# A change to a kernel

A Trainium2 kernel in raw Bass. Each change is traced through the code before it is run; then its result is given, and at the end why.

## The inputs

From the reference program:

~~~python
kernel_name = 'mk_flamingo_gated_d4_seqx_r4_3864b2'
~~~

The reference program's inputs, by name, type and shape:

~~~text
x: float32 [8, 256, 512]
ctx_2048: float32 [8, 256, 512]
g_xattn: float32 [4]
g_ffn: float32 [4]
L0_xattn_w: float32 [512]
L0_xattn_u: float32 [512]
L0_ffn_w_gate_up: float32 [2816, 512]
L0_ffn_w_down: float32 [512, 1408]
L0_ffn_norm_weight: float32 [512]
L1_xattn_Wq: float32 [512, 512]
L1_xattn_Wg: float32 [512, 512]
L1_xattn_bg: float32 [512]
L1_xattn_Wkv: float32 [1024, 512]
L1_xattn_Wo: float32 [512, 512]
L1_ffn_ln_gamma: float32 [512]
L1_ffn_ln_beta: float32 [512]
L1_ffn_spline_bases: float32 [64, 8, 16]
L1_ffn_spline_slopes: float32 [64, 8, 16]
L1_ffn_output_scale: float32 [64]
L2_xattn_time_decay: float32 [512]
L2_xattn_time_first: float32 [512]
L2_ffn_router_w: float32 [8, 512]
L2_ffn_down_w: float32 [8, 16, 512]
L2_ffn_up_w: float32 [8, 512, 16]
L3_xattn_decay: float32 []
L3_xattn_W_in: float32 [512, 512]
L3_xattn_b_in: float32 [512]
L3_xattn_W_out: float32 [512, 512]
L3_xattn_b_out: float32 [512]
L3_xattn_gamma: float32 [512]
L3_xattn_beta: float32 [512]
L3_ffn_Wq: float32 [512, 512]
L3_ffn_keys: float32 [4, 128, 2, 64]
L3_ffn_e_down: float32 [4096, 512]
L3_ffn_e_up: float32 [4096, 512]
~~~

## The kernel

This version passes the check below. Parts that the changes do not touch are left out, as marked.

~~~python
# ... lines 1 to 3 stand in the diff
ALU = mybir.AluOpType
ACT = mybir.ActivationFunctionType
F32 = mybir.dt.float32
BF16 = mybir.dt.bfloat16
F32R = mybir.dt.float32r
U32 = mybir.dt.uint32
AX = mybir.AxisListType
P = 128
B, T, D = 8, 256, 512
N = B * T
NT = N // P
DC = D // P
# ... lines 16 to 20 left out
NG = 5
CHUNKS = ((0, 3), (3, 7), (7, 11))
def here(i, h):
    return 2 * i + h + 3
def before(i, h):
    return 2 * i + h + 1
def both(i):
    return 2 * i + 4
class Phase:
    last = None
    def __init__(self, nc, name):
        self.nc, self.name, self.ctx, self.held = nc, name, ExitStack(), ExitStack()
        self.sems, self.before = [], Phase.last
    def sb(self, name, shape, dt=F32):
        return self.ctx.enter_context(self.nc.sbuf_tensor(f"{self.name}_{name}", shape, dt))
    def ps(self, name, shape, dt=F32):
        return self.ctx.enter_context(self.nc.psum_tensor(f"{self.name}_{name}", shape, dt))
    def sem(self, name):
        s = self.held.enter_context(self.nc.semaphore(f"{self.name}_{name}"))
        self.sems.append(s)
        return s
# ... lines 42 to 59 left out
        Phase.last = self
def count_from_two(eng, *sems):
    for s in sems:
        eng.sem_inc(s, 2)
# ... lines 64 to 73 left out
def rsqrt(dve, act_ask, act_said, asked, out, a, root, w, step, at):
    dve.wait_ge(step, at)
    dve.sem_inc(act_ask, 1)
# ... lines 77 to 87 left out
def row_chain(dve, stats, m, var, w1, w2, step, at):
    dve.tensor_tensor(w1, stats[:, :, 1], stats[:, :, 4], ALU.add).then_inc(step, 1)
    dve.tensor_tensor(w2, stats[:, :, 1], stats[:, :, 4], ALU.subtract).then_inc(step, 1)
# ... lines 91 to 98 left out
def wkv_phase(nc, R, A, name, gate, w_name, u_name, KV=None, rows_dram=None, raw=None, wu=None):
    ph = Phase(nc, name)
    first = KV is not None
# ... lines 102 to 107 stand in the diff
    root = w2 if first else ph.sb("root", [P, NT])
    w, u = wu or (ph.sb("w", [P, DC]), ph.sb("u", [P, DC]))
    a, eu, kb, lam, ntg = (ph.sb(n, [P, DC]) for n in ("a", "eu", "kb", "lam", "ntg"))
    V = [ph.sb(f"V{k}", [P, DC, T]) for k in range(3)]
    xn = [ph.sb(f"xn{h}", [P, TB, D]) for h in range(2)]
    ek = [ph.sb(f"ek{h}", [P, DC, T]) for h in range(2)]
    ev, p, q, den, s, r = (ph.sb(n, [P, DC, T]) for n in ("ev", "p", "q", "den", "s", "r"))
# ... lines 115 to 121 left out
    xn_ready, turned, ek_ready, ev_ready, q_ready, p_ready = (ph.sem(n) for n in ("xn", "turned", "ek", "ev", "q", "p"))
    den_ready, s_ready, p0_ready, ln_ready, r_ready = (ph.sem(n) for n in ("den", "s", "p0", "ln", "r"))
# ... lines 124 to 132 left out
    if first:
        g = ph.sb("g", [P, 8])
        W, LT, tio = ph.sb("W", [P, DC, 2 * D]), ph.sb("LT", [P, DC, T]), ph.sb("tio", [P, T])
        E = [ph.sb(f"E{h}", [P, DC, T]) for h in range(2)]
        se = [ph.sb(f"se{j}", [P, D]) for j in range(2)]
        sk = [[ph.sb(f"sk{h}{j}", [P, D]) for j in range(2)] for h in range(2)]
        sv = [[ph.sb(f"sv{h}{j}", [P, DC, P // HD, HD + 1]) for j in range(2)] for h in range(2)]
        kp_ps, vp_ps = [ph.ps(f"kp_ps{j}", [P, D]) for j in range(2)], ph.ps("vp_ps", [P, D])
        s_ps = ph.ps("s_ps", [P, 2, P // HD, HD + 1])
        x_in, g_in, W_in = [ph.sem(f"x_in{k}") for k in range(NG)], ph.sem("g_in"), [ph.sem(f"W_in{k}") for k in range(2)]
        wgu, wd, abs_sums = raw
        wd1 = wd[:, :, :].rearrange("p f n -> p (f n)")
        pieces = [(k, w[:, a:min(a + D, w.shape[1])]) for k, w in [(c, wgu[:, c, :]) for c in range(DC)] + [(DC, wd1)]
# ... lines 146 to 153 stand in the diff
        EB = A["L3_ffn_e_down"].shape[0]
        EU = EB // B
# ... lines 156 to 161 left out
    def _(sp):
        ctxT = A["ctxT"].rearrange("(c p) n -> p c n", p=P)
        def load_v(b):
            sp.dma_start(V[b % 3][:, :, :], ctxT[:, :, b * T:(b + 1) * T]).then_inc(v_in[b % 3], 16)
# ... lines 166 to 333 left out
    def _(act):
        def roots(k):
            sl = slice(k * GT, (k + 1) * GT)
# ... lines 337 to 339 left out
            act.activation(rstd[:, sl], root[:, sl], ACT.Exp, scale=-0.5).then_inc(rooted, 1)
        def normalise(b):
# ... lines 342 to 345 left out
            for j in range(TB):
                t = TB * b + j
                last = act.activation(xn[b % 2][:, j, :], X[:, t, :], ACT.Identity, bias=nm[:, t:t + 1], scale=rstd[:, t:t + 1])
            last.then_inc(xn_ready, 1)
        def weigh(b):
            h = b % 2
            if b >= 2:
                act.wait_ge(q_ready, b - 1)
                act.wait_ge(ev_ready, b - 1)
# ... lines 355 to 363 stand in the diff
                    last = act.activation(ek[h][:, c, :], k_ps[b % KS][:, c, :], ACT.Exp, bias=kb[:, c:c + 1])
                last.then_inc(ek_ready, 1)
        def first_column(b):
            act.wait_ge(v_in[b % 3], 16 * (b // 3 + 1))
            if b:
                act.wait_ge(s_ready, b)
            act.activation(p[:, :, 0:1], V[b % 3][:, :, 0:1], ACT.Copy).then_inc(p0_ready, 1)
        def invert(b):
            act.wait_ge(den_ready, b + 1)
# ... lines 373 to 376 left out
            act.activation(r[:, :, :], den[:, :, :], ACT.Ln).then_inc(ln_ready, 1)
            act.wait_ge(ln_ready, b + 1)
            act.activation(r[:, :, :], r[:, :, :], ACT.Exp, scale=-1.0).then_inc(r_ready, 1)
        def keep_x(b):
            for j in range(TB):
                t = TB * b + j
                act.wait_ge(yT_ready, t + 1)
                whole = y_ps[j][:, :, :].rearrange("p c n -> p (c n)")
                if b < B - 1:
                    act.activation(X[:, t, :], whole, ACT.Copy, accum_out=rowsum[:, t:t + 1]).then_inc(x_ready, 1)
                else:
                    act.activation(X[:, t, :], whole, ACT.Copy).then_inc(x_ready, 1)
# ... lines 389 to 426 left out
        if first:
            act.wait_ge(g_in, 32)
            act.activation(tg[:, :], g[:, :], ACT.Tanh).then_inc(gated, 1)
        act.preload_act_table_set("natural_log_exp_and_others")
        if first:
# ... lines 432 to 435 left out
            act.activation(a[:, :], w[:, :], ACT.Exp).then_inc(w_ready, 1)
        else:
            act.activation(w[:, :], w[:, :], ACT.Exp).then_inc(w_min, 1)
            act.wait_ge(w_min, 1)
            act.activation(a[:, :], w[:, :], ACT.Exp, scale=-1.0).then_inc(w_ready, 1)
            act.wait_ge(u_ready, 2)
            act.activation(eu[:, :], u[:, :], ACT.Exp).then_inc(w_ready, 1)
            roots(0)
            normalise(0)
            normalise(1)
# ... lines 446 to 451 stand in the diff
            roots(1)
        for i in range(B):
            if i + 1 < B and (i or not first):
                weigh(i + 1)
# ... lines 456 to 496 left out
    def _(pool):
        if first:
# ... lines 499 to 501 left out
            pool.affine_select(out=ident[:, :], in_=ident[:, :], compare_op=ALU.not_equal, fill=1.0, base=0,
                               pattern=[[-1, P]], channel_multiplier=1).then_inc(zeroed, 1)
# ... lines 504 to 509 left out
        if own:
            pool.memset(part[:, :], 1.0 / D).then_inc(part_made, 1)
            pool.wait_ge(part_made, 1)
            for b in range(B if first else B - 1):
                pool.wait_ge(x_ready, TB * (b + 1))
                ts = slice(TB * b, TB * (b + 1))
                pool.tensor_tensor(stats[:, ts, 1:5:3], rowsum[:, ts].unsqueeze(2).to_broadcast([P, TB, 2]),
                                   part[:, 0:1].unsqueeze(2).to_broadcast([P, TB, 2]), ALU.mult).then_inc(mean_ready, 1)
    @block.vector
    def _(dve):
        def row_group(k, n):
# ... lines 521 to 530 left out
            dve.sem_inc(var_ready, 1)
# ... lines 532 to 540 left out
                dve.memset(stats[:, sl, 5:6], 0.0)
            return n + 3
        def make_keys(b):
# ... lines 544 to 555 stand in the diff
            if b:
                dve.wait_ge(s_ready, b)
                dve.wait_ge(p_ready, b)
            dve.tensor_tensor(ev[:, :, :], ek[b % 2][:, :, :], V[b % 3][:, :, :], ALU.mult).then_inc(ev_ready, 1)
        def sums(b):
            if b:
                dve.wait_ge(den_ready, b)
            for c in range(DC):
                last = dve.tensor_tensor_scan(q[:, c, 1:T], a[:, c:c + 1].to_broadcast([P, T - 1]), ek[b % 2][:, c, 0:T - 1],
                                              0.0, ALU.mult, ALU.add)
            last.then_inc(q_ready, 1)
            if not first:
# ... lines 568 to 570 left out
                for c in range(DC):
                    last = dve.scalar_tensor_tensor(den[:, c, :], ek[b % 2][:, c, :], eu[:, c:c + 1], q[:, c, :], ALU.mult, ALU.add)
                last.then_inc(den_ready, 1)
            dve.wait_ge(ev_ready, b + 1)
            if b:
                dve.wait_ge(s_ready, b)
# ... lines 577 to 580 left out
        def ratio(b):
            h = b % 2
            if first:
                dve.wait_ge(q_ready, b + 1)
# ... lines 585 to 593 stand in the diff
                dve.wait_ge(m_ready, b)
            if first:
                dve.wait_ge(EV_ready, b + 1)
                dve.tensor_tensor(s[:, :, :], E[h][:, :, :], p[:, :, :], ALU.add).then_inc(s_ready, 1)
            else:
                for c in range(DC):
                    last = dve.scalar_tensor_tensor(s[:, c, :], ev[:, c, :], eu[:, c:c + 1], p[:, c, :], ALU.mult, ALU.add)
                last.then_inc(s_ready, 1)
        def invert(b):
            dve.wait_ge(r_ready, b + 1)
            dve.tensor_tensor(den[:, :, :], den[:, :, :], r[:, :, :], ALU.mult).then_inc(t_ready, 1)
            dve.wait_ge(s_ready, b + 1)
# ... lines 606 to 610 left out
            dve.scalar_tensor_tensor(y[:, :, :], den[:, :, :], -2.0, y[:, :, :], ALU.add, ALU.mult).then_inc(y_ready, 1)
# ... lines 612 to 628 left out
        at = 0
        if first:
            dve.memset(kb[:, :], -SHIFT).then_inc(u_ready, 2)
# ... lines 632 to 639 left out
                last = dve.tensor_scalar(LT[:, c, :], tio[:, :], lam[:, c:c + 1], -1.0, ALU.mult, ALU.mult)
            last.then_inc(step, 1)
            dve.wait_ge(zeroed, 2)
# ... lines 643 to 648 stand in the diff
            dve.wait_ge(made, 1)
            dve.tensor_scalar(kb[:, :], kb[:, :], -1.0, 19.0, ALU.mult, ALU.add).then_inc(u_ready, 1)
            dve.tensor_scalar(u[:, :], u[:, :], 83.0, None, ALU.min).then_inc(u_ready, 1)
# ... lines 652 to 657 left out
        if first:
            at = row_group(1, at)
            dve.wait_ge(gated, 1)
            dve.tensor_scalar(ntg[:, 0:1], tg[:, gate:gate + 1], -1.0, None, ALU.mult).then_inc(step, 1)
            at += 1
        for i in range(B):
            if first and 0 < i < B - 1:
                make_keys(i + 1)
            sums(i)
# ... lines 667 to 685 left out
def ternary_phase(nc, R, A, wgu_q, holes, unit, wgu, wd, sums):
    ph = Phase(nc, "ternary")
# ... lines 688 to 692 left out
    scaled, rounded, clipped, kept, done = (ph.sem(n) for n in ("scaled", "rounded", "clipped", "kept", "done"))
# ... lines 694 to 748 left out
def bitnet_phase(nc, R, A, wgu_q, wd_q, unit, hq, Wh, Wl, Wr, bg, gate):
    ph = Phase(nc, "L0f")
# ... lines 751 to 758 left out
    def two(n, shape, dt=F32):
# ... lines 760 to 897 left out
        def at(a, n, k=None):
# ... lines 899 to 925 left out
        def at(a, n, k=None):
# ... lines 927 to 1038 left out
def linear_attention_phase(nc, R, A, KV, Wh, Wl, bg, gate, room):
    ph = Phase(nc, "L1x")
    X, ident, tg, stats = R["X"], R["ident"], R["tg"], R["stats"]
    EPS, HD = 1e-6, 32
# ... lines 1043 to 1048 left out
    def two(n, shape, dt=F32):
# ... lines 1050 to 1058 left out
    step, lnv_ready, rooted, nm_ready, var_ready, cleared = (ph.sem(n) for n in ("step", "lnv", "rooted", "nm", "var", "cleared"))
# ... lines 1060 to 1135 left out
    def _(act):
# ... lines 1137 to 1151 left out
        def sums(s):
# ... lines 1153 to 1257 left out
def linker(eng, sem, at=0):
# ... lines 1259 to 1265 left out
def spline_phase(nc, R, A, gate, mean, tw, tu):
    ph = Phase(nc, "L1f")
    X, ident, ones, tg, stats = R["X"], R["ident"], R["ones"], R["tg"], R["stats"]
    NTL, NCL, SL, GR = 64, 8, 8, 16
    NP = NT // 2
# ... lines 1271 to 1284 left out
    cio, tio, kio = ph.sb("cio", [P, NCL]), ph.sb("tio", [P, NCL, SL]), ph.sb("kio", [P, GR])
# ... lines 1286 to 1298 left out
    row_in, sl_in, tab_in, io_made = ph.sem("row_in"), ph.sem("sl_in"), ph.sem("tab_in"), ph.sem("io_made")
    step, chain, asked, rooted = ph.sem("step"), ph.sem("chain"), ph.sem("asked"), ph.sem("rooted")
    nm_ready, own_made, sigs_ready, xn_ready, x_turned, sgT_ready, scored = (
        ph.sem(n) for n in ("nm", "own", "sigs", "xn", "x_turned", "sgT", "scored"))
# ... lines 1303 to 1314 left out
    kept, wsel_made, summed, copied, turned, turned_back, mixed, mixed_back, proj = (
        ph.sem(n) for n in ("kept", "wsel", "summed", "copied", "turned", "turned_back", "mixed", "mixed_back", "proj"))
# ... lines 1317 to 1339 left out
    def _(pool):
# ... lines 1341 to 1345 left out
        pool.affine_select(out=own[:, :, :], in_=own[:, :, :], compare_op=ALU.is_ge, fill=0.0, base=0,
                           pattern=[[P, DC], [-SL, NTL]], channel_multiplier=1).then_inc(own_made, 1)
        pool.wait_ge(own_made, 2)
        pool.affine_select(out=own[:, :, :], in_=own[:, :, :], compare_op=ALU.is_ge, fill=0.0, base=SL - 1,
                           pattern=[[-P, DC], [SL, NTL]], channel_multiplier=-1).then_inc(own_made, 1)
# ... lines 1351 to 1598 left out
def experts_phase(nc, R, A, gate, late_gate, mean, Wq, Kd, gamma, beta, pr, sel):
    ph = Phase(nc, "L2f")
    X, ident, tg, stats = R["X"], R["ident"], R["tg"], R["stats"]
    E, I = 8, 16
    EI = E * I
    NP = NT // 2
# ... lines 1605 to 1609 left out
    def two(n, shape):
# ... lines 1611 to 1637 left out
    def _(pool):
# ... lines 1639 to 1642 left out
        pool.affine_select(out=sel[:, :, :], in_=sel[:, :, :], compare_op=ALU.not_equal, fill=1.0, base=0,
                           pattern=[[-1, B], [0, P]], channel_multiplier=1).then_inc(sel_made, 1)
# ... lines 1645 to 1715 left out
    def _(dve):
# ... lines 1717 to 1757 left out
        def weigh(i):
            for h in range(2):
                t = 2 * i + h
                dve.wait_ge(a_turned, before(i, h))
                dve.tensor_tensor(a[h][:, :].rearrange("p (e k) -> p e k", k=I),
                                  H[:, bass.ds(t, 1), :].rearrange("p t (e k) -> p (t e) k", k=I),
                                  WT[:, bass.ds(t, 1), :].rearrange("p a b -> p (a b)").unsqueeze(2).to_broadcast([P, E, I]),
                                  ALU.mult).then_inc(a_ready, 1)
# ... lines 1766 to 1780 left out
def decay_phase(nc, R, gamma, beta, pr, sel, Wq, Kd, queries, sims, row):
    ph = Phase(nc, "L3x")
    X, stats = R["X"], R["stats"]
    HT, EARLY, HD, AT = NT // 2, 4, 4, NT - 3
    ident = R["ident"]
    m, var, rstd, root, w1, w2, mid, nmid, sq, rowsum = (
        ph.sb(n, [P, NT]) for n in ("m", "var", "rstd", "root", "w1", "w2", "mid", "nmid", "sq", "rowsum"))
# ... lines 1788 to 1797 left out
    hroot_ready, row_ready, xn_ready, turned, xT_ready, q_ready, qT_ready, s_ready, sims_ready = (
        ph.sem(n) for n in ("hroot", "row", "xn", "turned", "xT", "q", "qT", "s", "sims"))
    mid_ready, y_ready, sq_ready, root_ready, z_ready, xb_ready, x_ready, mean_ready, st_ready = (
        ph.sem(n) for n in ("mid", "y", "sq", "root", "z", "xb", "x", "mean", "st"))
# ... lines 1802 to 1891 left out
    def _(dve):
# ... lines 1893 to 1969 left out
        dve.wait_ge(s_ready, 2)
        dve.tensor_copy(sims[:, 1, :, :], s_ps[1]).then_inc(sims_ready, 1)
    ph.end()
def route_phase(nc, R, A, name, xT_dram, first, second, idx, wts, stat, gate, Wq, Kd, xT, sims, row):
    ph = Phase(nc, name)
    X, ident, stats = R["X"], R["ident"], R["stats"]
    NP = NT // 2
    HD, NK, KB = 4, 128, 8
    S = HD * KB
    E1 = A["L3_ffn_e_down"].shape[0]
    NQ, TG = 3, NT - NG
    tg = R["tg"]
    EARLY = 4
# ... lines 1983 to 1985 left out
    def two(n, shape, dt=F32):
        return [ph.sb(f"{n}{h}", shape, dt) for h in range(2)]
    xn, qT = two("xn", [P, D]), two("qT", [P, HD, P])
    best, at = two("best", [P, 2 * HD, KB]), two("at", [P, 2 * HD, KB], U32)
# ... lines 1990 to 1998 stand in the diff
    s_ps = [ph.ps(f"s_ps{h}", [P, 2 * HD, NK]) for h in range(2)]
    nm_ready, zeroed, io_made = ph.sem("nm"), ph.sem("zeroed"), ph.sem("io")
    step, chain, asked, rooted, xT_out, found, masked, keys_kept = ph.sem("step"), ph.sem("chain"), ph.sem("asked"), ph.sem("rooted"), ph.sem("xT_out"), ph.sem("found"), ph.sem("masked"), ph.sem("keys_kept")
    xn_ready, turned, xT_ready, q_ready, qT_ready, s_ready, sims_ready = (ph.pair_sem(n) for n in ("xn", "turned", "xT", "q", "qT", "s", "sims"))
    best_ready, at_ready, sums_ready, fin_ready, pk_ready, kept = (ph.pair_sem(n) for n in ("best", "at", "sums", "fin", "pk", "kept"))
# ... lines 2004 to 2006 left out
    def _(sp):
        for q, (a, b) in enumerate(CHUNKS):
            sp.wait_ge(xT_ready, b + 2)
            sp.dma_start(xT_dram[q][:, :, 0:(b - a) * P], xT[:, :, a * P:b * P]).then_inc(xT_out, 16)
# ... lines 2011 to 2034 stand in the diff
            pe.sem_inc(s, 4)
        def pair(i, *regroup):
            for h in range(2):
                pe.wait_ge(xn_ready, here(i, h))
                pe.wait_ge(xT_ready, before(i, h))
# ... lines 2040 to 2042 left out
            for h in range(2):
                pe.wait_ge(xT_ready, here(i, h))
                pe.wait_ge(qT_ready, before(i, h))
                for n in range(HD):
# ... lines 2047 to 2052 left out
            for h in range(2):
                pe.wait_ge(qT_ready, here(i, h))
                pe.wait_ge(sims_ready, before(i, h))
                for n in range(HD):
                    last = pe.matmul(s_ps[h][:, 2 * n:2 * n + 2, :], lhsT=qT[h][:, n, :], rhs=Kd[:, n, :], start=True, stop=True)
                last.then_inc(s_ready, 1)
        with pe.Fori(1, TG // 2) as i:
            pair(i, True, True)
        for i in range(TG // 2, NP):
            pair(i, 2 * i < TG, False)
        ph.tidy(pe)
    @block.scalar
# ... lines 2065 to 2072 stand in the diff
                           at[h][:, :, :].rearrange("p (n two) k -> p n two k", two=2), ACT.Copy).then_inc(places_kept, 1)
        def pair(i, more):
            for h in range(2):
                t = 2 * i + h
                act.wait_ge(turned, here(i, h))
                act.activation(xT[:, :, bass.ds(t * P, P)], t_ps[h][:, :, :], ACT.Copy).then_inc(xT_ready, 1)
# ... lines 2079 to 2081 left out
            for h in range(2):
                act.wait_ge(q_ready, here(i, h))
                act.wait_ge(s_ready, before(i, h))
                act.activation(qT[h][:, :, :], q_ps[h][:, :, :], ACT.Copy).then_inc(qT_ready, 1)
            for h in range(2):
                act.wait_ge(s_ready, here(i, h))
                act.wait_ge(at_ready, before(i, h))
# ... lines 2089 to 2094 stand in the diff
        act.activation(root[:, EARLY:], var[:, EARLY:], ACT.Sqrt).then_inc(rooted, 1)
        act.wait_ge(nm_ready, 1)
        for i in range(1, NP - 1):
            pair(i, True)
        pair(NP - 1, False)
# ... lines 2100 to 2108 stand in the diff
        dve.tensor_scalar(var[:, late], var[:, late], LN_EPS, None, ALU.add).then_inc(step, 1)
        n = rsqrt(dve, asked, rooted, 1, rstd[:, late], var[:, late], root[:, late], w1[:, late], step, n + 1)
# ... lines 2111 to 2118 stand in the diff
                dve.tensor_reduce(r[:, bass.ds(2 * i, 2), :].rearrange("p t s -> p (t s)"), M2[:, j, :, :], AX.X, ALU.add).then_inc(keys_kept, 1)
# ... lines 2120 to 2138 stand in the diff
                    last = dve.max_index(out=at[h][:, n, :], in_max=best[h][:, n, :], in_values=sims[h][:, n, :])
                last.then_inc(at_ready, 1)
            if masks:
                keep_keys(i - 1)
            for h in range(2):
                dve.wait_ge(sums_ready, here(i, h))
                dve.wait_ge(at_ready, here(i, h))
                for n in range(HD):
                    last = dve.max(out=FW[:, 2 * i + h, n * KB:(n + 1) * KB], in_=sums[h][:, n, :, :].rearrange("p a b -> p (a b)"))
                last.then_inc(fin_ready, 1)
            for h in range(2):
                t = 2 * i + h
                dve.wait_ge(fin_ready, here(i, h))
# ... lines 2152 to 2160 stand in the diff
            choose(i, True)
        link = linker(dve, chain)
        dve.wait_ge(pk_ready, 2 * NP + 2)
        link(dve.tensor_scalar(FW[:, :, :], FW[:, :, :], 0.0, None, ALU.max))
        link(dve.transpose(first[:, 1, :], FW[:, :, :].rearrange("p t s -> p (t s)")))
        dve.wait_ge(found, FS * (NP - 1) + 4)
        for j in range(2):
            mask(j)
# ... lines 2169 to 2173 left out
        link(dve.tensor_scalar(M[:, :], PH[:, :, :].rearrange("p t s -> p (t s)"), float(E1), float(NK - 1), ALU.is_ge, ALU.mult))
        link(dve.tensor_tensor(PK[:, :, :].rearrange("p t s -> p (t s)"), PK[:, :, :].rearrange("p t s -> p (t s)"), M[:, :], ALU.max))
# ... lines 2176 to 2178 left out
        for r, dst in ((PH, first[:, 0, :]), (PK, M[:, :])):
# ... lines 2180 to 2182 left out
def retrieve_phase(nc, R, A, name, xT_dram, rows_dram, first, second, idx, wts, stat, gate, out):
    ph = Phase(nc, name)
    X, tg = R["X"], R["tg"]
    NQ, CH = 3, 512
    TG, S, SG, LAG, ND = NT - NG, 32, 8, 12, 5
# ... lines 2188 to 2190 left out
    EB = A["L3_ffn_e_down"].shape[0]
    NP = EB // 2
    GR = CH // 4 // EB
    NO = TG * P // (4 * GR)
    N0 = tiles[0] * P // (4 * GR)
    def two(n, shape, dt=F32):
        return [ph.sb(f"{n}{h}", shape, dt) for h in range(2)]
    TS = 4 * GR
    G = ph.sb("G", [P, EB, CH // TS, TS])
    xc, xh, xl = ph.sb("xc", [P, DC, CH]), ph.sb("xh", [P, DC, CH], F32R), ph.sb("xl", [P, DC, CH], F32R)
    ed, edh, edl = two("ed", [P, DC, P]), two("edh", [P, DC, P], F32R), two("edl", [P, DC, P], F32R)
    eu, euh, eul = two("eu", [P, D]), two("euh", [P, D], F32R), two("eul", [P, D], F32R)
    at, ath, atl = two("at", [P, CH]), two("ath", [P, CH], F32R), two("atl", [P, CH], F32R)
    oh2, oh1 = two("oh2", [P, GR, P]), two("oh1", [P, 2 * GR, P])
    cmp1 = two("cmp1", [P, 2 * GR, EB])
    one = ph.sb("one", [P, 1])
# ... lines 2207 to 2213 left out
    io_made, zeroed = ph.sem("io"), ph.sem("zeroed")
    ed_in, eu_in, xc_in = [ph.sem(f"ed_in{h}") for h in range(2)], [ph.sem(f"eu_in{h}") for h in range(2)], ph.sem("xc_in")
    xh_ready, xl_ready = ph.sem("xh"), ph.sem("xl")
# ... lines 2217 to 2223 stand in the diff
    pairs_in = {}
    u = 0
# ... lines 2226 to 2232 left out
    def _(sp):
        def load_down(n, h):
            sp.wait_ge(edl_ready, n + 1)
            sp.dma_start(ed[h][:, :, :], A["L3_ffn_e_down"][bass.ds(n % EB, 1)].rearrange("e p c k -> p (e c) k")).then_inc(ed_in[h], 16)
        def load_up(n, h):
            sp.wait_ge(eul_ready, n + 1)
            sp.dma_start(eu[h][:, :], A["L3_ffn_e_up"][bass.ds(n % EB, 1)].rearrange("e p c -> p (e c)")).then_inc(eu_in[h], 16)
# ... lines 2240 to 2243 left out
        with sp.Fori(1, NQ * NP) as i:
# ... lines 2245 to 2253 left out
    def _(pool):
# ... lines 2255 to 2259 left out
        pool.iota(io[:, :], pattern=[[1, P]], base=0, channel_multiplier=0, allow_small_or_imprecise_dtypes=True).then_inc(io_made, 1)
        for h in range(2):
# ... lines 2262 to 2267 stand in the diff
            gather(up_rows, gu, gu_in, added, j)
        for q in range(NQ):
# ... lines 2270 to 2281 left out
        pool.wait_ge(added, NU - S)
# ... lines 2283 to 2285 left out
        pool.wait_ge(stored, 16 * (NQ + 1))
    @block.tensor
# ... lines 2288 to 2297 stand in the diff
            last.then_inc(g_ready, 1)
        def begin(q):
# ... lines 2300 to 2321 left out
        def turn(n, q, more, m, b, first=False, last=False):
# ... lines 2323 to 2325 left out
            if more:
                weigh(n + N0, 0, m, b)
            add_up(n, 0, q)
            if more:
                weigh(n + 1 + N0, 1, m, b)
            if not last:
                hidden(n + 2, 0, q)
            add_up(n + 1, 1, q, last)
# ... lines 2334 to 2345 stand in the diff
                    turn(n + 4 * k + 2 * d, q, more, m + 2 * k + d, (m + d) % 2)
            turn(n + 2 * NP - 2, q, more, m + NP - 1, (m + NP - 1) % 2, last=True)
    @block.scalar
    def _(act):
        count_from_two(act, edh_ready, euh_ready, sl_ready, ath_ready, G_ready)
        def down_high(n, h):
            act.wait_ge(ed_in[h], 16 * (n // 2) + 16)
            act.wait_ge(h_ready, n + 1)
            act.activation(edh[h][:, :, :], ed[h][:, :, :], ACT.Copy).then_inc(edh_ready, 1)
        def up_high(n, h):
            act.wait_ge(eu_in[h], 16 * (n // 2) + 16)
            act.wait_ge(used, n + 1)
            act.activation(euh[h][:, :], eu[h][:, :], ACT.Copy).then_inc(euh_ready, 1)
# ... lines 2359 to 2362 left out
        def high(n, h, cols):
            act.wait_ge(at_ready, n + 3)
            act.wait_ge(used, n + 1)
            act.activation(ath[h][:, 0:cols], at[h][:, 0:cols], ACT.Copy).then_inc(ath_ready, 1)
        def keep(n, q, k, h):
            act.wait_ge(g_ready, n + 3)
            s = bass.ds(2 * k + h, 1)
            Gs = G[:, s, :, :].rearrange("p o e (a l) -> p a (o e) l", a=4) if q % 2 else G[:, :, s, :].rearrange("p e o (a l) -> p a (e o) l", a=4)
            act.activation(Gs, g_ps[h][:, :, :].rearrange("p g (a e) -> p a e g", a=4), ACT.Copy).then_inc(G_ready, 1)
        def plain_rows(t):
            act.activation(xs[:, t % 2, :], X[:, TG + t, :], ACT.Identity, scale=stat[:, 1, t:t + 1], bias=stat[:, 0, t:t + 1]).then_inc(xs_ready, 1)
# ... lines 2374 to 2380 stand in the diff
        def hidden_units(q, k):
            at = [q, k - 1] if k else [q - 1, NP - 1]
            for j in pairs_in.get(tuple(at), ()):
                if j < NU and j % SG == SG - 1:
                    g = slice(j - SG + 1, j + 1)
                    act.wait_ge(dotted, j + 1)
                    act.activation(act_hid[:, g], hid[:, g], ACT.Silu).then_inc(hid_ready, 1)
                    if j % S == SG - 1 and 1 < j // S + 1 < NG:
                        plain_rows(j // S + 1)
        def high_x(q):
            act.wait_ge(xc_in, 16 * q + 16)
            act.wait_ge(h_ready, q * EB + 2)
            for c in range(DC):
                act.activation(xh[:, c, 0:tiles[q] * P], xc[:, c, 0:tiles[q] * P], ACT.Copy).then_inc(xh_ready, 1)
        def turn(q, k, more):
            n, cols = q * EB + 2 * k, tiles[q] * P
# ... lines 2397 to 2399 left out
            high(n, 0, cols)
# ... lines 2401 to 2419 left out
        act.wait_ge(zeroed, 1)
        act.activation(one[:, :], zero[:, 0:1], ACT.Silu)
        act.wait_ge(cleared, 2)
# ... lines 2423 to 2429 left out
        for q in range(NQ):
            if q == 0:
                for n in range(N0):
# ... lines 2433 to 2438 left out
    def _(dve):
        count_from_two(dve, edl_ready, eul_ready, at_ready, atl_ready, oh_ready)
        def one_hot(n, h):
# ... lines 2442 to 2450 stand in the diff
        def put_weights(m, b):
            dve.wait_ge(marked, m + 1)
            gs = bass.ds(m * 2 * GR, 2 * GR)
            dve.tensor_tensor(cmp1[b][:, :, :], cmp1[b][:, :, :], first[:, 1, gs].unsqueeze(2).to_broadcast([P, 2 * GR, EB]),
                              ALU.mult).then_inc(cmp_ready, 1)
        def weight(n, q, k, h):
# ... lines 2457 to 2461 left out
            dve.tensor_tensor(ah, ah, Ge, ALU.mult).then_inc(at_ready, 1)
        def low(n, h, cols):
            dve.wait_ge(ath_ready, n + 3)
            dve.tensor_tensor(atl[h][:, 0:cols], at[h][:, 0:cols], ath[h][:, 0:cols].bitcast(F32), ALU.subtract).then_inc(atl_ready, 1)
        def split_x(q):
            cols = tiles[q] * P
            for c in range(DC):
                dve.wait_ge(xh_ready, DC * q + c + 1)
                dve.tensor_tensor(xl[:, c, 0:cols], xc[:, c, 0:cols], xh[:, c, 0:cols].bitcast(F32), ALU.subtract).then_inc(xl_ready, 1)
        def down_low(n, h):
            dve.wait_ge(edh_ready, n + 3)
            dve.tensor_tensor(edl[h][:, :, :], ed[h][:, :, :], edh[h][:, :, :].bitcast(F32), ALU.subtract).then_inc(edl_ready, 1)
        def up_low(n, h):
            dve.wait_ge(euh_ready, n + 3)
            dve.tensor_tensor(eul[h][:, :], eu[h][:, :], euh[h][:, :].bitcast(F32), ALU.subtract).then_inc(eul_ready, 1)
        def dot(j):
            if j >= NU:
                return
            if j % S == 0:
                dve.wait_ge(xs_ready, j // S + 1)
# ... lines 2482 to 2484 left out
        def add_row(j):
# ... lines 2486 to 2495 left out
            dve.scalar_tensor_tensor(X[:, TG + j // S, :], gu[j % ND][:, :], coef[:, j:j + 1], X[:, TG + j // S, :],
# ... lines 2497 to 2501 left out
        def turn(q, k, more, ahead):
            n, cols = q * EB + 2 * k, tiles[q] * P
# ... lines 2504 to 2513 left out
                split_x(q + 1)
            m = (n + N0) // 2 + 2
# ... lines 2516 to 2522 stand in the diff
                put_weights(m, m % 2)
            gathered(js[1:2])
            if more:
                one_hot(n + N0 + 3, 1)
# ... lines 2527 to 2529 left out
        dve.wait_ge(io_made, 1)
        mark(0, 0, again=False)
        mark(1, 1, again=False)
# ... lines 2533 to 2536 left out
        mark(2, 0)
# ... lines 2538 to 2563 left out
def build(nc, A, out):
    with ExitStack() as ctx:
        def sb(name, shape, dt=F32):
            return ctx.enter_context(nc.sbuf_tensor(name, shape, dt))
# ... lines 2568 to 2571 left out
        xT = nc.dram_tensor("xT", (3, P, DC, D), F32, kind="Internal").ap()
        with nc.sbuf_tensor("X", [P, NT, D], F32) as X:
            R["X"] = X
            with nc.sbuf_tensor("KV", [P, B * DC, 33], F32) as KV, nc.sbuf_tensor("wgu", [P, DC, 2 * F], F32) as wgu, \
                    nc.sbuf_tensor("sums", [P, 35], F32) as sums, nc.sbuf_tensor("unit", [P, 3], F32) as unit:
# ... lines 2577 to 2579 left out
                with nc.sbuf_tensor("wd", [P, F // P, D], F32) as wd:
                    wkv_phase(nc, R, A, "L0x", 0, "L0_xattn_w", "L0_xattn_u", KV, raw=(wgu, wd, sums))
                    ternary_phase(nc, R, A, wgu_q, holes, unit, wgu, wd, sums)
                with nc.sbuf_tensor("Wh", [P, 3 * DC, D], F32R) as Wh, nc.sbuf_tensor("Wl", [P, 3 * DC, D], F32R) as Wl, \
                        nc.sbuf_tensor("bg", [P, DC], F32) as bg:
                    with nc.sbuf_tensor("Wr", [P, 3 * DC, D], F32) as Wr:
# ... lines 2586 to 2592 left out
            with nc.sbuf_tensor("tw", [P, DC], F32) as tw, nc.sbuf_tensor("tu", [P, DC], F32) as tu:
                spline_phase(nc, R, A, 5, mean, tw, tu)
                wkv_phase(nc, R, A, "L2x", 2, "L2_xattn_time_decay", "L2_xattn_time_first", rows_dram=rows, wu=(tw, tu))
            with nc.sbuf_tensor("Wq", [P, DC, D], F32) as Wq, nc.sbuf_tensor("Kd", [P, 4, 2 * P], F32) as Kd:
                with nc.sbuf_tensor("gamma", [P, D], F32) as gamma, nc.sbuf_tensor("beta", [P, D], F32) as beta, \
                        nc.sbuf_tensor("pr", [B, D], F32) as pr, nc.sbuf_tensor("sel", [B, B, P], F32) as sel:
                    experts_phase(nc, R, A, 6, 3, mean, Wq, Kd, gamma, beta, pr, sel)
                    with nc.sbuf_tensor("queries", [P, DC, N], F32) as queries, nc.sbuf_tensor("sims", [P, 2, 8, P], F32) as sims, \
                            nc.sbuf_tensor("row", [P, 3, NT], F32) as row:
# ... lines 2602 to 2646 left out
~~~

## The check

Each version is built for the chip and then run in the instruction-level simulator with its race detector on. The run must end, and the outputs must be finite and agree with the reference within bounds. A version can fail by a data race, a semaphore race, a deadlock, NaN or inf, wrong values, a read of memory that it has not written, or a refusal by the build. The simulator fills memory that was never written with NaN and refuses most reads of bytes that still belong to an earlier tile. The race detector takes semaphore waits and drains, with what follows from them, as order. Queue order serves between TensorE's matmuls and transposes, except in the row-tile case below; on another engine it does not order a compute instruction's write after an earlier compute instruction's read, whatever the distance. It also counts as data races, when nothing orders them, two engines on one PSUM bank and 32-partition quadrant, reads included; two matmuls from different row tiles of one tiling mode into one bank and quadrant; and two Pool instructions in which different Q7 cores both read or both write the same 16 partitions, the cores being counted from each operand's start partition. A wait on an engine's compute instruction covers its earlier compute instructions. Most reads of SBUF or PSUM bytes last written under another tensor's name are refused, padding included.

## Change 1, to the kernel above

~~~diff
--- before.py
+++ after.py
@@ -1,3 +1,4 @@
+import math
 from contextlib import ExitStack
 import concourse.bass as bass
 from concourse import mybir
@@ -102,6 +103,7 @@
     X, ident, tg, stats = R["X"], R["ident"], R["tg"], R["stats"]
     HD = 32
     SHIFT, CAP = 20.0, 62.0
+    E_MAX = math.exp(CAP - SHIFT)
     GT = NT // 4 if first else NT
     NG = NT // GT
     m, var, rstd, w1, w2, nm = (ph.sb(n, [P, NT]) for n in ("m", "var", "rstd", "w1", "w2", "nm"))
@@ -146,8 +148,8 @@
                   for a in range(0, w.shape[1], D)]
         junk = tio.bitcast(BF16)
         raw_in, summed = [ph.sem(f"raw_in{k}") for k in range(DC + 1)], ph.sem("summed")
-        zeroed, gated, filled, kc_ready, kb_ready, E_ready, EV_ready = (
-            ph.sem(n) for n in ("zeroed", "gated", "filled", "kc", "kb_c", "E", "EV"))
+        zeroed, gated, filled, kc_ready, bonus_ready, E_ready, EV_ready = (
+            ph.sem(n) for n in ("zeroed", "gated", "filled", "kc", "bonus", "E", "EV"))
         kp_ready, vp_ready, sr_ready, se_ready, sk_ready, sv_ready, S_ready, KV_ready = (
             ph.sem(n) for n in ("kp", "vp", "sr", "se", "sk", "sv", "S", "KV"))
     else:
@@ -355,9 +357,14 @@
                 if not first:
                     act.wait_ge(den_ready, b - 1)
             if first:
-                act.wait_ge(kb_ready, b + 1)
+                act.wait_ge(kc_ready, b + 1)
+                if b >= 2:
+                    act.wait_ge(s_ready, b - 1)
+                for c in range(DC):
+                    last = act.activation(E[h][:, c, :], ek[h][:, c, :], ACT.Exp, bias=eu[:, c:c + 1])
+                last.then_inc(E_ready, 1)
+                act.wait_ge(E_ready, b + 1)
                 act.activation(ek[h][:, :, :], ek[h][:, :, :], ACT.Exp, bias=kb[:, 0:1]).then_inc(ek_ready, 1)
-                act.activation(E[h][:, :, :], E[h][:, :, :], ACT.Exp, bias=kb[:, 0:1]).then_inc(E_ready, 1)
             else:
                 act.wait_ge(turned, b + 1)
                 for c in range(DC):
@@ -446,6 +453,8 @@
         act.wait_ge(made, 1)
         act.wait_ge(u_ready, 2)
         first_column(0)
+        if first:
+            act.wait_ge(bonus_ready, 1)
         weigh(0)
         if first:
             weigh(1)
@@ -544,12 +553,6 @@
             h = b % 2
             dve.wait_ge(turned, b + 1)
             dve.tensor_tensor(ek[h][:, :, :], k_ps[0][:, :, :], LT[:, :, :], ALU.add).then_inc(kc_ready, 1)
-            dve.wait_ge(kc_ready, b + 1)
-            if b >= 2:
-                dve.wait_ge(s_ready, b - 1)
-            for c in range(DC):
-                last = dve.tensor_scalar(E[h][:, c, :], ek[h][:, c, :], u[:, c:c + 1], CAP, ALU.add, ALU.min)
-            last.then_inc(kb_ready, 1)
         def value(b):
             dve.wait_ge(ek_ready, b + 1)
             dve.wait_ge(v_in[b % 3], 16 * (b // 3 + 1))
@@ -585,9 +588,9 @@
                 if b:
                     dve.wait_ge(y_ready, b)
                 dve.wait_ge(E_ready, b + 1)
-                dve.tensor_tensor(den[:, :, :], E[h][:, :, :], q[:, :, :], ALU.add).then_inc(den_ready, 1)
+                dve.scalar_tensor_tensor(den[:, :, :], E[h][:, :, :], E_MAX, q[:, :, :], ALU.min, ALU.add).then_inc(den_ready, 1)
                 dve.wait_ge(den_ready, b + 1)
-                dve.tensor_tensor(E[h][:, :, :], E[h][:, :, :], V[b % 3][:, :, :], ALU.mult).then_inc(EV_ready, 1)
+                dve.scalar_tensor_tensor(E[h][:, :, :], E[h][:, :, :], E_MAX, V[b % 3][:, :, :], ALU.min, ALU.mult).then_inc(EV_ready, 1)
             dve.wait_ge(p_ready, b + 1)
             dve.wait_ge(p0_ready, b + 1)
             if b:
@@ -643,6 +646,7 @@
             dve.tensor_copy(R["identb"][:, :], ident[:, :])
             at += 2
             dve.wait_ge(step, at)
+            dve.tensor_scalar(eu[:, :], u[:, :], -SHIFT, None, ALU.add).then_inc(bonus_ready, 1)
             make_keys(0)
         else:
             dve.tensor_scalar(kb[:, :], u[:, :], SHIFT + 19.0, 83.0, ALU.max, ALU.min).then_inc(made, 1)
@@ -1990,9 +1994,9 @@
     sums, pk = two("sums", [P, HD, KB, KB]), two("pk", [P, HD, KB], U32)
     I, FW, PK = ph.sb("I", [P, 2, 2, S]), ph.sb("FW", [P, NT, S]), ph.sb("PK", [P, NT, S])
     PH = ph.sb("PH", [P, NT, S])
-    kio, near = ph.sb("kio", [P, 2, KB]), ph.sb("near", [P, 3])
-    rank = ph.sb("rank", [P, 2, 2, S])
-    M2, M = ph.sb("M2", [P, 2, 2 * S, KB]), ph.sb("M", [P, NT * S])
+    kio, near = ph.sb("kio", [P, 2, KB, 2 * S], BF16), ph.sb("near", [P, 3])
+    rank, place = ph.sb("rank", [P, 2, 2, S]), ph.sb("place", [P, 2, 2 * S], BF16)
+    there, M2, M = ph.sb("there", [P, 2, KB, 2 * S], BF16), ph.sb("M2", [P, 2, 2 * S, KB]), ph.sb("M", [P, NT * S])
     FS = 6
     t_ps = [ph.ps(f"t_ps{h}", [P, DC, P]) for h in range(2)]
     q_ps = [ph.ps(f"q_ps{h}", [P, HD, P]) for h in range(2)]
@@ -2011,24 +2015,42 @@
         sp.wait_ge(xT_out, 16 * NQ)
     @block.gpsimd
     def _(pool):
+        pool.sem_inc(sums_ready, 2)
         for k, v in enumerate((-(KB - 1) / 2, KB * MAGIC, -KB * MAGIC)):
             pool.memset(near[:, k:k + 1], v).then_inc(zeroed, 1)
         pool.wait_ge(zeroed, 3)
-        pool.iota(kio[:, 0, :], pattern=[[KB, KB]], base=0, channel_multiplier=0, allow_small_or_imprecise_dtypes=True).then_inc(io_made, 1)
-        pool.iota(kio[:, 1, :], pattern=[[1, KB]], base=0, channel_multiplier=0, allow_small_or_imprecise_dtypes=True).then_inc(io_made, 1)
-        with pool.Fori(0, NP) as i:
+        for j, step_ in ((0, KB), (1, 1)):
+            pool.iota(kio[:, j, :, :], pattern=[[step_, KB], [0, 2 * S]], base=0, channel_multiplier=0,
+                      allow_small_or_imprecise_dtypes=True).then_inc(io_made, 1)
+        def add_sides(i):
+            for h in range(2):
+                pool.wait_ge(best_ready, here(i, h))
+                pool.wait_ge(pk_ready, before(i, h))
+                bh = best[h][:, :, :].rearrange("p (n two) k -> p n two k", two=2)
+                pool.tensor_tensor(sums[h][:, :, :, :], bh[:, :, 0, :].unsqueeze(3).to_broadcast([P, HD, KB, KB]),
+                                   bh[:, :, 1, :].unsqueeze(2).to_broadcast([P, HD, KB, KB]), ALU.add).then_inc(sums_ready, 1)
+        def split_places(i):
             pool.wait_ge(kept, both(i))
+            high, whole = place[:, 0, :].rearrange("p (t s) -> p t s", t=2), rank[:, 1, :, :]
             for k in range(3):
-                pool.tensor_tensor(rank[:, 0, :, :], rank[:, 0 if k else 1, :, :],
+                pool.tensor_tensor(high if k == 2 else rank[:, 0, :, :], rank[:, 0, :, :] if k else whole,
                                    near[:, k:k + 1].unsqueeze(2).to_broadcast([P, 2, S]), ALU.add).then_inc(found, 1)
                 pool.wait_ge(found, FS * i + k + 1)
-            pool.tensor_tensor(rank[:, 1, :, :], rank[:, 1, :, :], rank[:, 0, :, :], ALU.subtract).then_inc(found, 1)
+            pool.tensor_tensor(place[:, 1, :].rearrange("p (t s) -> p t s", t=2), whole, high, ALU.subtract).then_inc(found, 1)
+        def put_keys(i):
             pool.wait_ge(places_kept, 2 * i + 2)
             for j in range(2):
                 pool.wait_ge(masked, 2 * i + 1 + j)
-                M4 = M2[:, j, :, :].rearrange("p (a s) k -> p a s k", s=KB)
-                pool.tensor_tensor(M4, M4, I[:, j, :, :].rearrange("p t (n k) -> p (t n) k", k=KB).unsqueeze(2).to_broadcast([P, 2 * HD, KB, KB]),
+                pool.tensor_tensor(M2[:, j, :, :].rearrange("p (a s) k -> p k a s", s=KB), there[:, j, :, :].rearrange("p k (a s) -> p k a s", s=KB),
+                                   I[:, j, :, :].rearrange("p t (n k) -> p k (t n)", k=KB).unsqueeze(3).to_broadcast([P, KB, 2 * HD, KB]),
                                    ALU.mult).then_inc(found, 1)
+        add_sides(0)
+        with pool.Fori(0, NP - 1) as i:
+            split_places(i)
+            add_sides(i + 1)
+            put_keys(i)
+        split_places(NP - 1)
+        put_keys(NP - 1)
     @block.tensor
     def _(pe):
         for s in (turned, q_ready, s_ready):
@@ -2065,8 +2087,12 @@
     def _(act):
         for s in (xn_ready, xT_ready, qT_ready, sims_ready):
             act.sem_inc(s, 4)
+        act.sem_inc(kept, 2)
         def normalise(t, h):
             act.activation(xn[h][:, :], X[:, t, :], ACT.Identity, bias=nm[:, bass.ds(t, 1)], scale=rstd[:, bass.ds(t, 1)]).then_inc(xn_ready, 1)
+        def ranks(i, h):
+            act.wait_ge(pk_ready, here(i, h))
+            act.activation(rank[:, 1, h, :].rearrange("p (n k) -> p n k", k=KB), pk[h][:, :, :], ACT.Copy).then_inc(kept, 1)
         def places(i, h):
             act.wait_ge(at_ready, here(i, h))
             act.activation(I[:, :, h, :].rearrange("p j (n k) -> p n j k", k=KB),
@@ -2089,6 +2115,8 @@
                 act.activation(sims[h], s_ps[h][:, :, :], ACT.Copy).then_inc(sims_ready, 1)
                 act.wait_ge(found, FS * (i - 1))
                 places(i - 1, h)
+            for h in range(2):
+                ranks(i - 1, h)
         for h in range(2):
             normalise(2 + h, h)
         act.wait_ge(asked, 1)
@@ -2100,9 +2128,11 @@
         act.wait_ge(found, FS * (NP - 1))
         for h in range(2):
             places(NP - 1, h)
+        for h in range(2):
+            ranks(NP - 1, h)
     @block.vector
     def _(dve):
-        count_from_two(dve, best_ready, at_ready, sums_ready, fin_ready, pk_ready, kept)
+        count_from_two(dve, best_ready, at_ready, fin_ready, pk_ready)
         late = slice(EARLY, NT)
         n = row_stats(dve, stats[:, late, :], m[:, late], var[:, late], w1[:, late], w2[:, late], step, 0)
         dve.wait_ge(step, n)
@@ -2111,8 +2141,8 @@
         dve.wait_ge(step, n)
         dve.scalar_tensor_tensor(nm[:, late], m[:, late], -1.0, rstd[:, late], ALU.mult, ALU.mult).then_inc(nm_ready, 1)
         def mask(j):
-            dve.tensor_tensor(M2[:, j, :, :], rank[:, j, :, :].rearrange("p t s -> p (t s)").unsqueeze(2).to_broadcast([P, 2 * S, KB]),
-                              kio[:, j, :].unsqueeze(1).to_broadcast([P, 2 * S, KB]), ALU.is_equal).then_inc(masked, 1)
+            dve.tensor_tensor(there[:, j, :, :], place[:, j, :].unsqueeze(1).to_broadcast([P, KB, 2 * S]), kio[:, j, :, :],
+                              ALU.is_equal).then_inc(masked, 1)
         def keep_keys(i):
             for j, r in ((0, PH), (1, PK)):
                 dve.wait_ge(found, FS * i + 5 + j)
@@ -2120,19 +2150,17 @@
         def choose(i, masks):
             for h in range(2):
                 dve.wait_ge(sims_ready, here(i, h))
-                if h and masks:
-                    dve.wait_ge(found, FS * (i - 1) + 4)
-                    mask(0)
+                if i:
+                    dve.wait_ge(sums_ready, before(i, h))
                 for n in range(2 * HD):
                     last = dve.max(out=best[h][:, n, :], in_=sims[h][:, n, :])
                 last.then_inc(best_ready, 1)
             if masks:
-                mask(1)
+                dve.wait_ge(found, FS * (i - 1) + 4)
+                for j in range(2):
+                    mask(j)
             for h in range(2):
                 dve.wait_ge(best_ready, here(i, h))
-                bh = best[h][:, :, :].rearrange("p (n two) k -> p n two k", two=2)
-                dve.tensor_tensor(sums[h][:, :, :, :], bh[:, :, 0, :].unsqueeze(3).to_broadcast([P, HD, KB, KB]),
-                                  bh[:, :, 1, :].unsqueeze(2).to_broadcast([P, HD, KB, KB]), ALU.add).then_inc(sums_ready, 1)
                 if i:
                     dve.wait_ge(places_kept, 2 * i + h - 1)
                 for n in range(2 * HD):
@@ -2152,9 +2180,6 @@
                 for n in range(HD):
                     last = dve.max_index(out=pk[h][:, n, :], in_max=FW[:, t, n * KB:(n + 1) * KB], in_values=sums[h][:, n, :, :].rearrange("p a b -> p (a b)"))
                 last.then_inc(pk_ready, 1)
-            for h in range(2):
-                dve.wait_ge(pk_ready, here(i, h))
-                dve.tensor_copy(rank[:, 1, h, :].rearrange("p (n k) -> p n k", k=KB), pk[h][:, :, :]).then_inc(kept, 1)
         dve.wait_ge(io_made, 2)
         choose(0, False)
         for i in range(1, NP):
@@ -2217,7 +2242,8 @@
     edh_ready, edl_ready, euh_ready, eul_ready = (ph.pair_sem(n) for n in ("edh", "edl", "euh", "eul"))
     h_ready, sl_ready, at_ready, ath_ready, atl_ready, used = (ph.pair_sem(n) for n in ("h", "sl", "at", "ath", "atl", "used"))
     oh_ready, g_ready, G_ready = (ph.pair_sem(n) for n in ("oh", "g", "G"))
-    marked, cmp_ready, oh1_ready, cleared = (ph.sem(n) for n in ("marked", "cmp", "oh1", "cleared"))
+    HM = N0 // 2 + 2
+    marked, cmp_ready, oh1_ready, lower_ready, cleared = (ph.sem(n) for n in ("marked", "cmp", "oh1", "lower", "cleared"))
     gd_in, gu_in = [ph.sem(f"gd_in{k}") for k in range(ND)], [ph.sem(f"gu_in{k}") for k in range(ND)]
     xs_ready, dotted, hid_ready, coef_ready, added = (ph.sem(n) for n in ("xs", "dotted", "hid", "coef", "added"))
     summed, y_ready, stored, out_last = ph.sem("summed"), ph.sem("y"), ph.sem("stored"), ph.sem("out_last")
@@ -2262,6 +2288,18 @@
             pool.memset(oh1[h][:, :, :], 0.0).then_inc(cleared, 1)
         pool.memset(zero[:, :], 0.0).then_inc(zeroed, 1)
         up_rows = A["L3_ffn_e_up"].rearrange("e p c -> (e p) c")
+        pool.wait_ge(zeroed, 1)
+        for m in range(HM):
+            if m:
+                pool.wait_ge(lower_ready, m)
+            pool.wait_ge(cmp_ready, m + 1)
+            if m >= 2:
+                pool.wait_ge(g_ready, 2 * m)
+            for a in (2, 3):
+                rows_ = slice(a * EB, (a + 1) * EB)
+                last = pool.tensor_copy(oh1[m % 2][rows_, :, rows_], cmp1[m % 2][rows_, :, :])
+            last.then_inc(lower_ready, 1)
+        pool.wait_ge(lower_ready, HM)
         for j in range(ND):
             gather(rows_dram[:, :], gd, gd_in, dotted, j)
         for j in range(ND):
@@ -2288,10 +2326,12 @@
     def _(pe):
         count_from_two(pe, h_ready, used, g_ready)
         ph.tidy(pe)
-        def weigh(n, h, m, b):
+        def weigh(n, h, m, b, head=False):
             pe.wait_ge(oh_ready, n + 3)
             if h == 0:
                 pe.wait_ge(oh1_ready, m + 1)
+                if head:
+                    pe.wait_ge(lower_ready, m + 1)
             pe.wait_ge(G_ready, n + 1)
             for g in range(GR):
                 last = pe.matmul(g_ps[h][:, g, :], lhsT=oh2[h][:, g, :], rhs=oh1[b][:, h * GR + g, :], start=True, stop=True)
@@ -2334,12 +2374,14 @@
         pe.wait_ge(zeroed, 1)
         with pe.Fori(0, N0 // 4) as i:
             for n in range(4):
-                weigh(4 * i + n, n % 2, 2 * i + n // 2, n // 2)
+                weigh(4 * i + n, n % 2, 2 * i + n // 2, n // 2, head=True)
         for q in range(NQ):
             pe.wait_ge(xl_ready, DC * (q + 1))
             n = q * EB
             hidden(n, 0, q)
             m, more = (n + N0) // 2, q < NQ - 1
+            if q == 0:
+                pe.wait_ge(lower_ready, HM)
             turn(n, q, more, m, m % 2, first=True)
             with pe.Fori(0, (NP - 2) // 2) as k:
                 for d in (1, 2):
@@ -2374,7 +2416,7 @@
         def spread(m):
             act.wait_ge(cmp_ready, m + 1)
             act.wait_ge(g_ready, 2 * m)
-            for a in range(4):
+            for a in range(2 if m < HM else 4):
                 rows_ = slice(a * EB, (a + 1) * EB)
                 last = act.activation(oh1[m % 2][rows_, :, rows_], cmp1[m % 2][rows_, :, :], ACT.Copy)
             last.then_inc(oh1_ready, 1)
@@ -2442,9 +2484,11 @@
             dve.wait_ge(g_ready, n + 1)
             dve.tensor_tensor(oh2[h][:, :, :], io[:, :].unsqueeze(1).to_broadcast([P, GR, P]),
                               second[:, bass.ds(n * GR, GR)].unsqueeze(2).to_broadcast([P, GR, P]), ALU.is_equal).then_inc(oh_ready, 1)
-        def mark(m, b, again=True):
+        def mark(m, b, again=True, head=True):
             if again:
                 dve.wait_ge(oh1_ready, m - 1)
+                if head:
+                    dve.wait_ge(lower_ready, m - 1)
             gs = bass.ds(m * 2 * GR, 2 * GR)
             dve.tensor_tensor(cmp1[b][:, :, :], io[:, 0:EB].unsqueeze(1).to_broadcast([P, 2 * GR, EB]),
                               first[:, 0, gs].unsqueeze(2).to_broadcast([P, 2 * GR, EB]), ALU.is_equal).then_inc(marked, 1)
@@ -2516,7 +2560,7 @@
             if more:
                 one_hot(n + N0 + 2, 0)
             if 2 * m < NO:
-                mark(m, m % 2)
+                mark(m, m % 2, head=m < HM + 2)
             if ahead:
                 down_low(n + 3, 1)
             if 2 * m < NO:
~~~

### Trace

1. Hunks in order.
 - Import `math`; new `E_MAX = exp(42)`, about 1.7e18.
 - Semaphore `kb_ready` becomes `bonus_ready`.
 - `weigh` on Scalar now forms `E[h]` from raw `ek[h]` with bias `eu`, after `kc_ready` and `s_ready`.
 - Scalar waits `bonus_ready` before `weigh(0)`.
 - `make_keys` loses its `E` write and two waits.
 - `ratio` applies the minimum in two `scalar_tensor_tensor`.
 - Vector writes `eu = u - SHIFT`.
 - Route: `kio` becomes BF16 [P,2,8,64]; new BF16 `place`, `there`.
 - Pool takes the pair sums (`add_sides`), splits places, writes `M2`.
 - Scalar takes the `rank[:, 1]` copies (`ranks`) and counts `kept`.
 - Vector's `mask` writes `there`; `sums` and `kept` leave Vector.
 - Retrieve: `HM`, `lower_ready`; Pool copies partitions 64 to 127 of `oh1` for m < HM, Scalar the rest; PE and `mark` wait on `lower_ready`.

2. `eu` and `E` in the first wkv phase. `eu` is allocated for both forms and written by `dve.tensor_scalar(eu..., u...)` after `dve.wait_ge(step, at)`, where the old `make_keys(0)` also began reading `u`. Scalar waits `bonus_ready` 1 before `weigh(0)`, so the bias is written under its own name. `weigh(0)` waits `kc_ready` 1 and `weigh(1)` waits 2; each `make_keys` adds 1. Raw `ek` is read for `E`, then `act.wait_ge(E_ready, b + 1)` precedes the in-place exponential, so read-then-write is ordered.

3. Does `E[h]` of b overwrite a read of b-2? `weigh(2)` waits `s_ready` 1; the last read of `E[0]` for batch 0 is the add that increments `s_ready`. For b = 7 the wait is 6, batch 5. Closed. Does the new Scalar wait make a cycle? It was on Vector in `make_keys(b)` before, upstream of the same `weigh(b)`, so the dependency is unchanged.

4. Did the removed waits in `make_keys` protect `ek[h]`? Its readers of b-2 are the scan (`q_ready` b-1, awaited in `ratio(b-2)`), the `ev` product (`ev_ready`, awaited in `sums`), and Scalar's exponentials (`ek_ready`, awaited in `value`). None relied on `s_ready` or `kb_ready`. Vector no longer reads raw `ek`, so Scalar's in-place write needs no extra wait.

5. Values: min(x+u, 62) then exp(x-20) equals min(exp(x+u-20), exp(42)). The minimum is taken before `den` and before the product with `V`. `den` then waits `den_ready` before `E` is overwritten in place. Operands are SBUF tensors and an fp32 immediate, which the Trainium skill gives VectorE.

6. Route, counts. `sums_ready` starts at 2 by Pool; `add_sides(0)` makes 3 and 4, which is `here(0, h)`. For i = 1, `before(1, 0)` = 3 is the Vector wait before `best[0]` is rewritten: Pool's read of `best[0]` is done. `add_sides(1)` waits `pk_ready` 3 and 4, Vector's last reads of `sums`. `kept` starts at 2 on Scalar; `ranks(0)` makes it 4 = `both(0)`; with NP = 8, `ranks(7)` makes 18 = `both(7)`. Per pair `found` rises 3 + 1 + 2 = 6 = FS. Each semaphore has one incrementing engine.

7. Buffers in route.
 - `rank[:, 1]`: `ranks(i-1)` follows `wait_ge(found, FS * (i - 1))`, so Pool's pair i-2 has read it. After the loop the wait is 42 before `ranks(7)`.
 - `pk[h]`: Vector rewrites it in `choose(i)` after `found` 6(i-1)+4; Pool reaches that only after `kept` `both(i-1)`, so Scalar's read is ordered.
 - `place`: Pool's `split_places(i+1)` follows `put_keys(i)`, which waited `masked` 2i+2, both masks.
 - `there`: `mask` of pair i waits `found` 6i+4, past the reads of pair i-1.
 - `M2[j]`: `put_keys(i)` waits a mask issued in `choose(i+1)`, after `keep_keys(i-1)` in `choose(i)`; a wait covers earlier Vector work.
 - `rank[:, 0]`: each step waits `found`, so Pool's rewrites follow its reads.

8. Is there a cycle? Take i = 1. Vector writes `best` from the `sims` of pair 1, then waits `found` 4. Pool's `split_places(0)` needs `kept` 4, from Scalar `ranks(0)` in `pair(1)`, which needs `pk_ready` 4 from `choose(0)` and `sims` of pair 1 copied, needing `at_ready` of pair 0. `choose(0)` needs `add_sides(0)`, which precedes the Pool loop. Then masks, `add_sides(1)` (best ready, `pk_ready` 4), `put_keys(0)` (`places_kept` 2, `masked` 2), then `keep_keys(0)`. In the middle, `places(3)` needs `found` 18, pair 2's `put_keys`, masked in `choose(3)`. Last: Vector masks after `found` 46, Pool puts 47 and 48. No cycle.

9. Shapes and exactness. `place` high is a multiple of 8 up to 56, low 0 to 7; bf16 holds both, as it does `kio`. `M2` viewed as "p k a s" is [P,8,8,8]; `there` and the broadcast of `I` have the same shape, (t n) merges since 4*8 = 32. `M2[a*8+s, k]` gets (place equals k's value) times `I[t, n, k]`, the old result. All Pool operands are in SBUF. Growth is about 4.3 KiB per partition; the total cannot be formed.

10. Retrieve numbers. Four row blocks of EB cover 128 partitions, so EB = 32, GR = 4, N0 = 24, HM = 14. Pool m = 0 waits `cmp_ready` 1; m = 13 waits `g_ready` 26, units through 23, the end of PE's head. Unit 2m-3 needs only `lower_ready` m-1, so head progress has no cycle. The gathers now wait for the head; lines that might want a gathered row before it ends are left out, while the printed `gathered` call sits with the turns.

11. Do the Pool cores collide? Counted from start partition 64, core 0 writes 64 to 79, where core 4 did the `oh1` memset. The Trainium skill's GPSIMD page warns that consecutive Pool instructions are no barrier between cores. `pool.wait_ge(zeroed, 1)` waits on a memset after both `oh1` memsets, covering them. Blocks 2 and 3 are disjoint; successive m wait `lower_ready`; the gathers follow `lower_ready` HM.

12. Other sides. `mark(2)` waits `lower_ready` 1, so Pool has read `cmp1[0]`; `mark(15)` waits 14, and `m < HM + 2` drops it from 16 on. PE waits `lower_ready` m+1 in the head and HM before turn 0, covering m = 12 and 13. `spread(14)`, all four blocks, waits `g_ready` 28, unit 25, whose PE wait had covered Pool's m = 12. Pool's rewrite at m waits `g_ready` 2m, both units of m-2. The index is a Python integer where `if 2 * m < NO` already decides on it.

13. Nothing fails in the printed lines. The riskiest new access is Pool's write into `oh1` from start partition 64, closed by `pool.wait_ge(zeroed, 1)`; next is `pk[h]`, closed through `kept` and `found`. The remaining doubt is the left-out head of retrieve and the mixed bf16/fp32 operands on Pool. The forecast is a pass.

Verdict before the run: it passes the check (chance of passing: 82 in 100).

### Result

The version passed the check. It also gave the right result on a Trainium2 chip.

## Why change 1 passed

A near version failed with a data race:

~~~text
RaceCondition: Serialization hazard (Pool instruction with Q7 core 4 writing SBUF partitions 64-79 then Pool instruction with Q7 core 0 writing SBUF partitions 64-79): the earlier instruction is Pool instruction #300 and engine Pool is only synchronized with Pool instructions through #297 when the current instruction issues; two Q7 cores both reading, or both writing, the same 16 SBUF partitions at the same time can corrupt data and hang the Pool engine (seen on trn2 hardware). Make the Pool engine wait for the earlier instruction's completion before it issues the current one.
Earlier instruction:
[cut]
~~~

From that version to this one:

~~~diff
--- before.py
+++ after.py
@@ -2289,5 +2289,8 @@
         pool.memset(zero[:, :], 0.0).then_inc(zeroed, 1)
         up_rows = A["L3_ffn_e_up"].rearrange("e p c -> (e p) c")
+        pool.wait_ge(zeroed, 1)
         for m in range(HM):
+            if m:
+                pool.wait_ge(lower_ready, m)
             pool.wait_ge(cmp_ready, m + 1)
             if m >= 2:
@@ -2297,4 +2300,5 @@
                 last = pool.tensor_copy(oh1[m % 2][rows_, :, rows_], cmp1[m % 2][rows_, :, :])
             last.then_inc(lower_ready, 1)
+        pool.wait_ge(lower_ready, HM)
         for j in range(ND):
             gather(rows_dram[:, :], gd, gd_in, dotted, j)
~~~

The place most open to breakage is the new Pool copy into `oh1[m % 2][rows_, :, rows_]` with `rows_` starting at partition 64. By the check's rule that Q7 cores count from each operand's start partition, core 0 writes 64-79 there. The memsets of `oh1` and `zero`, placed just before, start at partition 0, so core 4 writes 64-79. The rule that decides is in the check and the message: two Q7 cores must not both write the same 16 partitions unordered. The GPSIMD page adds that consecutive Pool instructions are no barrier between cores.

`pool.wait_ge(zeroed, 1)` keeps it right. It waits for the `zero` memset, which is issued after both `oh1` memsets, so it covers all three before the first copy.

The near version lacked that line. Its message names core 4, then core 0, on 64-79, with Pool synchronized only through #297 while the earlier writer is #300. The printed order, an iota, two `oh1` memsets and the `zero` memset, makes #300 likely the `zero` memset and #297 the iota, since `io_made` reaches Pool back through Vector's `cmp_ready`. In that version `cmp_ready` therefore gave the first copy no order with the memsets. The same listed lines add `pool.wait_ge(lower_ready, m)` between successive copies and `pool.wait_ge(lower_ready, HM)` before the gathers; no run shows whether either of these is needed.

The trace in hindsight. The forecast was right. Step 11 decided it: it counted the cores from start 64, met core 4 of the memset, and closed on `pool.wait_ge(zeroed, 1)`. One number is false: step 9's "about 4.3 KiB". `kio` grows from 64 to 2,048 bytes, `place` adds 256 and `there` 2,048, so growth is 4,288 bytes, about 4.2 KiB. The other recounted values hold: `kept` 18, `found` 46 to 48, `HM` 14, `g_ready` 26. Step 10 left the gather order to unseen lines and step 12 inferred a Python index; the pass settles both for the build and the simulator, and the mixed bf16 and fp32 Pool operands too. The chip run also gave the right result.

To carry over. When a Pool instruction starting at a nonzero partition is added after full-height Pool work, count the Q7 cores from each start partition and look for a completion wait on the last earlier instruction that touches those partitions with other cores.
